# A change to a kernel

A Trainium2 kernel in Tile for eight cores. Each change is traced through the code before it is run; then its result is given, and at the end why.

## The inputs

From the reference program:

~~~python
kernel_name = 'mk_audio_tower_d1_tok_audfeat512_r4_d92cd5'
~~~

The reference program's inputs, by name, type and shape, before any split over the cores:

~~~text
x: bfloat16 [16, 750, 128]
L0_tok_W1: bfloat16 [128, 512]
L0_tok_b1: bfloat16 [512]
L0_tok_W2: bfloat16 [512, 512]
L0_tok_b2: bfloat16 [512]
L0_tok_W3: bfloat16 [512, 1]
L0_tok_b3: bfloat16 [1]
L0_attn_gamma: bfloat16 [128]
L0_attn_beta: bfloat16 [128]
L0_attn_wq1: bfloat16 [512, 128]
L0_attn_wqd: bfloat16 [512, 3]
L0_attn_wk1: bfloat16 [512, 128]
L0_attn_wkd: bfloat16 [512, 3]
L0_attn_wv1: bfloat16 [512, 128]
L0_attn_wvd: bfloat16 [512, 3]
L0_attn_wout: bfloat16 [128, 512]
L0_ffn_gate_w: bfloat16 [128, 16]
L0_ffn_w1: bfloat16 [16, 128, 512]
L0_ffn_b1: bfloat16 [16, 512]
L0_ffn_w2: bfloat16 [16, 512, 128]
L0_ffn_b2: bfloat16 [16, 128]
L0_ffn_sw1: bfloat16 [128, 512]
L0_ffn_sb1: bfloat16 [512]
L0_ffn_sw2: bfloat16 [512, 128]
L0_ffn_sb2: bfloat16 [128]
~~~

## The kernel

This version passes the check below.

~~~python
import math
import numpy as np
import concourse.bass as bass
import concourse.tile as tile
from concourse import mybir
from concourse.kernels.custom_comms.mesh import tile_mesh_allgather_device, tile_mesh_alltoall_device
F32 = mybir.dt.float32
F16 = mybir.dt.float16
I32 = mybir.dt.int32
BF16 = mybir.dt.bfloat16
ALU = mybir.AluOpType
ACT = mybir.ActivationFunctionType
AX = mybir.AxisListType
P = 125
GROUPS = [list(range(8))]
EPS = 1e-5
K = 15
NIT = 5
OFF = [0, 125, 375]
POFF = [0, 375, 625]
def input_shard_spec():
    return {"x": (("core_a", "core_b", "hbm"), None, None)}
def _bf16(a):
    import ml_dtypes
    return np.ascontiguousarray(np.asarray(a, np.float32).astype(ml_dtypes.bfloat16))
def kernel(tc, ins, outs):
    nc = tc.nc
    out = outs[0]
    V, S, G, T = nc.vector, nc.scalar, nc.gpsimd, nc.tensor
    def inl(name, arr):
        return nc.inline_tensor(arr, name=name)
    c_ident = inl("c_ident", _bf16(np.eye(128)))
    c_ident16 = inl("c_ident16", np.eye(128).astype(np.float16))
    c_f32 = np.zeros((P, 2 * P + 375 + 1), np.float32)
    c_f32[:, 0:P] = np.triu(np.ones((P, P)), 1)
    c_f32[:, P:2 * P] = 1.0
    c_f32[:, 2 * P:2 * P + 375] = -np.arange(375)
    c_f32[:, 2 * P + 375] = -0.5
    c_f32 = inl("c_f32", c_f32)
    slopes = [2.0 ** -(i + 1) for i in range(8)]
    j = np.arange(375)
    sel = np.zeros((128, 4, 375), np.float32)
    for par in range(2):
        for hh in range(4):
            sl = slopes[2 * hh + par]
            b = 64 * par
            sel[b + hh, hh] = 1.0
            sel[b + 4 + hh, hh] = 1.0
            sel[b + 8, hh] = sl
            sel[b + 9, hh] = sl
            sel[b + 10, hh] = sl * (j // 128 * 128)
            sel[b + 11, hh] = sl * (j % 128)
    c_sel = inl("c_sel", _bf16(sel))
    mc = np.zeros((P, 3, 128), np.float32)
    for ic in range(3):
        i = ic * P + np.arange(P)
        for b in (0, 64):
            mc[:, ic, b + 8] = -(i // 128 * 128)
            mc[:, ic, b + 9] = -(i % 128)
            mc[:, ic, b + 10] = 1
            mc[:, ic, b + 11] = 1
    c_m = inl("c_m", _bf16(mc))
    cm4 = np.zeros((128, 4, P), np.float32)
    g, a = np.arange(64)[:, None], np.arange(P)[None, :]
    for b in (0, 64):
        cm4[b:b + 64, 0] = (a // 2 == g)
        cm4[b:b + 64, 1] = np.where(a < 2 * g, -1e30, 0.0)
        cm4[b:b + 64, 2] = (a == 2 * g + 1)
        cm4[b:b + 64, 3] = np.where(a == 2 * g, -1e30, 0.0)
    c_mask = inl("c_mask", _bf16(cm4))
    c_k = inl("c_k", _bf16(np.broadcast_to(np.concatenate([np.repeat(np.arange(K) + 1, 48), np.ones(P)]), (P, 48 * K + P))))
    pm = np.zeros((P, 3, 3, P), np.float32)
    for t in range(375):
        pm[t % P, t // P, t % 3, t // 3] = 1.0
    c_perm = inl("c_perm", pm.astype(np.float16))
    c_iota = inl("c_iota", np.broadcast_to(np.arange(64) + 1.0, (P, 64)).astype(np.float16))
    c_tri = inl("c_tri", _bf16(np.triu(np.ones((P, P)), 1)))
    bs = np.zeros((128, 2), np.float32)
    bs[:64, 0] = 1.0
    bs[64:, 1] = 1.0
    c_bs = inl("c_bs", bs)
    with tc.tile_pool(name="cst", bufs=1) as cst, tc.tile_pool(name="work", bufs=2) as wk, \
            tc.tile_pool(name="att", bufs=2) as at, \
            tc.tile_pool(name="ps", bufs=4, space=bass.MemoryType.PSUM) as ps, \
            tc.tile_pool(name="ps2", bufs=2, space=bass.MemoryType.PSUM) as ps2:
        def p1(shape, dt=F32):
            return ps.tile(shape, dt, name="p1", tag="p1")
        def p2(shape, dt=F32):
            return ps2.tile(shape, dt, name="p2", tag="p2")
        def row(ap):
            flat = ap[:] if len(ap.shape) == 1 else ap[:, :].flatten()
            return flat.rearrange("(r c) -> r c", c=128)
        rows_a = cst.tile([12, 128], BF16, name="rows_a")
        nc.scalar.dma_start(out=rows_a[0:4, :], in_=row(ins["L0_tok_b1"]))
        x_sb = cst.tile([P, 2, 6, 128], BF16, name="x_sb")
        nc.sync.dma_start(out=x_sb[:, 0], in_=ins["x"][0].rearrange("(p k) c -> p k c", k=6))
        nc.scalar.dma_start(out=rows_a[4:8, :], in_=row(ins["L0_tok_b2"]))
        ident = cst.tile([128, 128], BF16, name="ident")
        nc.sync.dma_start(out=ident[:], in_=c_ident[:, :])
        nc.scalar.dma_start(out=rows_a[8:12, :], in_=row(ins["L0_tok_W3"]))
        w1t = cst.tile([128, 512], BF16, name="w1t")
        nc.sync.dma_start(out=w1t[:], in_=ins["L0_tok_W1"][:, :])
        one1 = wk.tile([1, 8], F32, name="one1", bufs=1)
        V.memset(one1[:], 0.0)
        S.activation(one1[:], one1[:], ACT.Gelu)
        nc.sync.dma_start(out=x_sb[:, 1], in_=ins["x"][1].rearrange("(p k) c -> p k c", k=6))
        w2t = cst.tile([128, 4, 512], BF16, name="w2t")
        nc.sync.dma_start(out=w2t[:], in_=ins["L0_tok_W2"][:, :].rearrange("(k p) d -> p k d", p=128))
        wq_n, wd_n = [], []
        ident16 = cst.tile([128, 128], F16, name="ident16")
        for t in "qkv":
            w = cst.tile([128, 4, 128], BF16, name=f"w{t}n")
            nc.sync.dma_start(out=w[:], in_=ins[f"L0_attn_w{t}1"][:, :].rearrange("(k p) c -> p k c", p=128))
            wq_n.append(w)
            d = cst.tile([128, 4, 3], BF16, name=f"w{t}dn")
            nc.sync.dma_start(out=d[:], in_=ins[f"L0_attn_w{t}d"][:, :].rearrange("(k p) c -> p k c", p=128))
            wd_n.append(d)
            if t == "q":
                nc.sync.dma_start(out=ident16[:], in_=c_ident16[:, :])
        b3 = cst.tile([P, 1], BF16, name="b3")
        nc.sync.dma_start(out=b3[:], in_=ins["L0_tok_b3"][:].rearrange("(a b) -> a b", a=1).broadcast_to((P, 1)))
        cf = cst.tile([P, 2 * P + 376], F32, name="cf")
        nc.sync.dma_start(out=cf[:], in_=c_f32[:, :])
        stri, ones, negio, mhalf = cf[:, 0:P], cf[:, P:2 * P], cf[:, 2 * P:2 * P + 375], cf[:, 2 * P + 375:2 * P + 376]
        rows_b = cst.tile([70, 128], BF16, name="rows_b")
        r = 0
        where = {}
        for key in ("L0_attn_gamma", "L0_attn_beta", "L0_ffn_sb1", "L0_ffn_b1"):
            n = math.prod(ins[key].shape) // 128
            nc.sync.dma_start(out=rows_b[r:r + n, :], in_=row(ins[key]))
            where[key] = 12 + r
            r += n
        wo_n = cst.tile([128, 512], BF16, name="wo_n")
        nc.sync.dma_start(out=wo_n[:], in_=ins["L0_attn_wout"][:, :])
        selt = cst.tile([128, 4, 375], BF16, name="selt")
        nc.sync.dma_start(out=selt[:], in_=c_sel[:, :, :])
        cmask = cst.tile([128, 4, P], BF16, name="cmask")
        nc.sync.dma_start(out=cmask[:], in_=c_mask[:, :, :])
        Mt = [cst.tile([P, 3, 128], BF16, name=f"Mt{b}") for b in range(2)]
        for b in range(2):
            nc.sync.dma_start(out=Mt[b][:], in_=c_m[:, :, :])
        gw = cst.tile([128, 16], BF16, name="gw")
        nc.sync.dma_start(out=gw[:], in_=ins["L0_ffn_gate_w"][:, :])
        sw1 = cst.tile([128, 512], BF16, name="sw1")
        nc.sync.dma_start(out=sw1[:], in_=ins["L0_ffn_sw1"][:, :])
        sw2 = cst.tile([128, 4, 128], BF16, name="sw2")
        nc.sync.dma_start(out=sw2[:], in_=ins["L0_ffn_sw2"][:, :].rearrange("(k p) c -> p k c", p=128))
        bb2 = cst.tile([17, 128], BF16, name="bb2")
        nc.sync.dma_start(out=bb2[0:16, :], in_=ins["L0_ffn_b2"][:, :])
        nc.sync.dma_start(out=bb2[16:17, :], in_=ins["L0_ffn_sb2"][:].rearrange("(a b) -> a b", a=1))
        kio = cst.tile([P, 48 * K + P], BF16, name="kio")
        nc.sync.dma_start(out=kio[:], in_=c_k[:, :])
        onesb = kio[:, 48 * K:]
        perm = cst.tile([P, 3, 3, P], F16, name="perm")
        nc.sync.dma_start(out=perm[:], in_=c_perm[:, :, :, :])
        iotaX = cst.tile([P, 64], F16, name="iotaX")
        nc.sync.dma_start(out=iotaX[:], in_=c_iota[:, :])
        tri = cst.tile([P, P], BF16, name="tri")
        nc.sync.dma_start(out=tri[:], in_=c_tri[:, :])
        bsel = cst.tile([128, 2], F32, name="bsel")
        nc.sync.dma_start(out=bsel[:], in_=c_bs[:, :])
        tk_cm = tc.tile_pool(name="tok", bufs=1)
        tk = tk_cm.__enter__()
        cols = cst.tile([128, 82], F32, name="cols")
        w3c = cst.tile([128, 4], BF16, name="w3c")
        where["L0_tok_b1"], where["L0_tok_b2"] = 0, 4
        def cols_a():
            pc = p1([128, 12], BF16)
            T.transpose(pc[:], rows_a[:], ident[:12, :12])
            V.tensor_copy(cols[:, 0:12], pc[:])
            V.tensor_copy(w3c[:], pc[:, 8:12])
        def cols_b():
            pc = p1([128, 70], BF16)
            T.transpose(pc[:], rows_b[:], ident[:70, :70])
            V.tensor_copy(cols[:, 12:82], pc[:])
        def col(key, i):
            r0 = where[key]
            return cols[:, r0 + i:r0 + i + 1]
        D = tk.tile([P, 3, 375], F32, name="D")
        for ic in range(3):
            G.iota(D[:, ic, :], pattern=[[1, 375]], base=-ic * P, channel_multiplier=-1, allow_small_or_imprecise_dtypes=True)
            G.affine_select(D[:, ic, :], D[:, ic, :], pattern=[[-1, 375]], compare_op=ALU.is_ge, fill=-3.0e38,
                            base=ic * P, channel_multiplier=1)
        tab = cst.tile([P, 8, 750], F32, name="tab")
        for h in range(8):
            for ic in range(3):
                w = (ic + 1) * P
                G.tensor_scalar(tab[:, h, OFF[ic]:OFF[ic] + w], D[:, ic, 0:w], slopes[h], 1.0, ALU.mult, ALU.mult)
        xT = tk.tile([128, 2, 6, P], BF16, name="xT")
        xneg = tk.tile([P, 2, 6, 128], BF16, name="xneg")
        h1 = tk.tile([128, 4, 1500], F16, name="h1")
        h2 = tk.tile([128, 4, 1500], F16, name="h2")
        xTf = xT[:].rearrange("p b k c -> p (b k c)")
        def transp_x(b):
            pt = p2([128, 2, 1024], BF16)
            for k in range(6):
                T.transpose(pt[:, k // 3, (k % 3) * 128:(k % 3) * 128 + P], x_sb[:, b, k, :], ident[:P, :P])
            for h in range(2):
                V.tensor_copy(xT[:, b, 3 * h:3 * h + 3, :], pt[:, h, 0:384].rearrange("p (k c) -> p k c", c=128)[:, :, 0:P])
            V.tensor_scalar(xneg[:, b], x_sb[:, b], -1.0, None, ALU.mult)
        def layer1(b, d):
            pm = p2([128, 2, 512])
            for q in range(2):
                T.matmul(pm[:, q, 0:375], w1t[:, d * 128:(d + 1) * 128], xTf[:, b * 750 + q * 375: b * 750 + q * 375 + 375])
            S.activation(h1[:, d, b * 750:(b + 1) * 750].rearrange("p (q c) -> p q c", q=2), pm[:, :, 0:375], ACT.Gelu,
                         bias=col("L0_tok_b1", d))
        def layer2(b, d):
            pm = p2([128, 2, 512])
            for k in range(4):
                for q in range(2):
                    T.matmul(pm[:, q, 0:375], w2t[:, k, d * 128:(d + 1) * 128],
                             h1[:, k, b * 750 + q * 375: b * 750 + q * 375 + 375], start=(k == 0), stop=(k == 3))
            S.activation(h2[:, d, b * 750:(b + 1) * 750].rearrange("p (q c) -> p q c", q=2), pm[:, :, 0:375], ACT.Gelu,
                         bias=col("L0_tok_b2", d))
        pzs = {}
        def zpart(b, d):
            if d == 0:
                pzs[b] = p1([P, 6])
            for k in range(6):
                T.matmul(pzs[b][:, k:k + 1], h2[:, d, b * 750 + k * P: b * 750 + (k + 1) * P], w3c[:, d:d + 1],
                         start=(d == 0 and k == 0), stop=(d == 3), skip_group_check=True)
        wT = {t: cst.tile([128, 3, 512], F16, name=f"wT{t}") for t in "qkv"}
        woT = cst.tile([128, 4, 128], BF16, name="woT")
        def fold():
            for ti, t in enumerate("qkv"):
                for tap in range(3):
                    fo = wk.tile([128, 4, 128], F16, name="fo", tag="fo", bufs=3)
                    for k in range(4):
                        V.tensor_scalar(fo[:, k, :], wq_n[ti][:, k, :], wd_n[ti][:, k, tap:tap + 1],
                                        0.125 if t == "q" else 1.0, ALU.mult, ALU.mult)
                    yield
                    pt = p1([128, 512], F16)
                    for k in range(4):
                        T.transpose(pt[:, k * 128:(k + 1) * 128], fo[:, k, :], ident16[:])
                    V.tensor_copy(wT[t][:, tap, :], pt[:])
                    yield
            pt = p1([128, 512], BF16)
            for k in range(4):
                T.transpose(pt[:, k * 128:(k + 1) * 128], wo_n[:, k * 128:(k + 1) * 128], ident[:])
            V.tensor_copy(woT[:].rearrange("p k c -> p (k c)"), pt[:])
            yield
        b3h = cst.tile([P, 1], F32, name="b3h")
        V.tensor_scalar(b3h[:], b3[:], 0.5, None, ALU.mult)
        h0 = cst.tile([P, 2, 3, 128], F32, name="h0")
        xnT = cst.tile([128, 2, 377], F16, name="xnT")
        V.memset(xnT[:, :, 0:2], 0.0)
        mv = cst.tile([P, 2, 3, 2], F32, name="mv")
        rstd = cst.tile([P, 2, 3], F32, name="rstd")
        vv = cst.tile([P, 2, 3], F32, name="vv")
        def rsqrt_b(b, mul, add):
            V.tensor_scalar(vv[:, b], mv[:, b, :, 1], mul, add, ALU.mult, ALU.add)
            G.tensor_tensor(rstd[:, b], vv[:, b], mhalf.broadcast_to((P, 3)), ALU.pow)
        def resample(b):
            pz = pzs[b]
            imp = wk.tile([P, 6], F32, name="imp")
            S.activation(imp[:], pz[:], ACT.Tanh, bias=b3h[:], scale=0.5)
            if b:
                S.activation(one1[:], one1[:], ACT.Exp)
            V.tensor_scalar(imp[:], imp[:], 0.5, 0.5 + 1e-5, ALU.mult, ALU.add)
            rs = wk.tile([P, 1], F32, name="rs")
            V.reduce_sum(rs[:], imp[:], axis=AX.X)
            pp = p1([P, 2])
            T.matmul(pp[:, 0:1], stri, rs[:])
            T.matmul(pp[:, 1:2], ones, rs[:])
            cs = wk.tile([P, 7], F32, name="cs")
            V.tensor_copy(cs[:, 0:1], pp[:, 0:1])
            V.tensor_tensor_scan(cs[:, 1:7], ones[:, 0:6], imp[:], cs[:, 0:1], ALU.mult, ALU.add)
            sc = wk.tile([P, 1], F32, name="sc")
            V.reciprocal(sc[:], pp[:, 1:2])
            V.tensor_scalar(cs[:], cs[:], sc[:], 375.0, ALU.mult, ALU.mult)
            yield
            px = p1([P, 3, 128])
            first = True
            for k in range(7):
                u = wk.tile([P, 375], F16, name="u", bufs=4)
                (G if b and k in (2, 5) else V).tensor_scalar(u[:], negio, cs[:, k:k + 1], 1.0, ALU.add, ALU.min)
                C = wk.tile([P, 375], F16, name="C", bufs=6)
                if k % 2 or b:
                    S.activation(C[:], u[:], ACT.Relu)
                else:
                    V.tensor_scalar(C[:], u[:], 0.0, None, ALU.max)
                for n in range(3):
                    cc = C[:, n * P:(n + 1) * P]
                    if k > 0:
                        T.matmul(px[:, n, :], cc, x_sb[:, b, k - 1, :], start=first, stop=(k == 6), skip_group_check=True)
                        first = False
                    if k < 6:
                        T.matmul(px[:, n, :], cc, xneg[:, b, k, :], start=first, stop=False, skip_group_check=True)
                        first = False
                yield
            (S.copy if b else V.tensor_copy)(h0[:, b], px[:])
            if b:
                yield
            for n in range(3):
                st = wk.tile([P, 6], F32, name="st")
                V.bn_stats(st[:], h0[:, b, n, :])
                V.bn_aggr(mv[:, b, n, :], st[:])
            rsqrt_b(b, 1.0 + EPS, EPS * EPS + EPS)
            yield
            for n in range(3):
                xn = wk.tile([P, 128], F16, name="xn")
                V.tensor_scalar(xn[:], h0[:, b, n, :], mv[:, b, n, 0:1], rstd[:, b, n:n + 1], ALU.subtract, ALU.mult)
                pt = p1([128, P], F16)
                T.transpose(pt[:], xn[:], ident16[:P, :P])
                o = xnT[:, b, 2 + n * P:2 + (n + 1) * P]
                if b:
                    S.activation(o, pt[:], ACT.Identity, bias=col("L0_attn_beta", 0), scale=col("L0_attn_gamma", 0))
                else:
                    V.tensor_scalar(o, pt[:], col("L0_attn_gamma", 0), col("L0_attn_beta", 0), ALU.mult, ALU.add)
                yield
        def steps(g, n=1):
            for _ in range(n):
                next(g, None)
        def drain(*gs):
            gs = list(gs)
            while gs:
                for g in list(gs):
                    try:
                        next(g)
                    except StopIteration:
                        gs.remove(g)
        zw = wk.tile([128, 512], BF16, name="zw", bufs=1)
        V.memset(zw[:], 0.0)
        def warm(n):
            pw = p2([128, 2, 512])
            for i in range(n):
                T.matmul(pw[:, i % 2, :], zw[:, 0:128], zw[:])
        warm(8)
        fo = fold()
        transp_x(0)
        cols_a()
        for d in range(4):
            layer1(0, d)
            if d == 1:
                transp_x(1)
        for d in range(4):
            layer2(0, d)
            steps(fo, 3)
            if d:
                zpart(0, d - 1)
        layer1(1, 0)
        zpart(0, 3)
        rs0 = resample(0)
        steps(rs0)
        cols_b()
        for d in range(1, 4):
            layer1(1, d)
            steps(fo, 3)
        steps(rs0, 2)
        for d in range(4):
            layer2(1, d)
            if d:
                zpart(1, d - 1)
            steps(rs0, 3)
        drain(rs0)
        zpart(1, 3)
        drain(fo)
        warm(8)
        h3 = cst.tile([P, 2, 3, 128], F32, name="h3")
        qks, vts, PTs, Rs = {}, {}, {}, {}
        def qkv(b):
            qk = at.tile([128, 2, 4, 375], F16, name="qk", tag="qk")
            qks[b] = qk
            for d in range(4):
                for ti, t in enumerate("qk"):
                    pm = p1([128, 375])
                    for tap in range(3):
                        T.matmul(pm[:], wT[t][:, tap, d * 128:(d + 1) * 128], xnT[:, b, tap:tap + 375],
                                 start=(tap == 0), stop=(tap == 2))
                    S.copy(qk[:, ti, d, :], pm[:])
                    yield
            vt = at.tile([P, 3, 8, 65], F16, name="vt")
            vts[b] = vt
            V.memset(vt[:, :, :, 64:65], 1.0)
            for jc in range(3):
                pm = p1([P, 512])
                for tap in range(3):
                    T.matmul(pm[:], xnT[:, b, tap + jc * P: tap + (jc + 1) * P], wT["v"][:, tap, :],
                             start=(tap == 0), stop=(tap == 2))
                S.copy(vt[:, jc, :, 0:64], pm[:].rearrange("p (h c) -> p h c", c=64))
                yield
        def smax(b):
            qk = qks[b]
            mx = wk.tile([P, 3, 8], F32, name="mxs")
            for hp in range(4):
                for ic in range(3):
                    w = (ic + 1) * P
                    if b:
                        pss = [p1([P, w])[:] for _ in range(2)]
                    else:
                        pair = p2([P, 2, 512])
                        pss = [pair[:, par, 0:w] for par in range(2)]
                    for par in range(2):
                        sl = slice(64 * par, 64 * par + 64)
                        T.matmul(pss[par], qk[sl, 0, hp, ic * P:(ic + 1) * P], qk[sl, 1, hp, 0:w])
                    for par in range(2):
                        h = 2 * hp + par
                        junk = at.tile([P, 375], F32, name="junk")
                        V.tensor_tensor_reduce(junk[:, 0:w], pss[par], tab[:, h, OFF[ic]:OFF[ic] + w], scale=1.0,
                                               scalar=-3.0e38, op0=ALU.add, op1=ALU.max, accum_out=mx[:, ic, h:h + 1])
                    yield
            ng = wk.tile([P, 3, 8], F32, name="ng")
            V.tensor_scalar(ng[:], mx[:], -1.0, None, ALU.mult)
            R = at.tile([128, 375], BF16, name="R")
            Rs[b] = R
            for par in range(2):
                hs = slice(par, 8, 2)
                hi = Mt[b][:, :, 64 * par:64 * par + 4]
                V.tensor_copy(hi, ng[:, :, hs])
                V.tensor_tensor(Mt[b][:, :, 64 * par + 4:64 * par + 8], ng[:, :, hs], hi, ALU.subtract)
            for ic in range(3):
                pt = p1([128, P], BF16)
                T.transpose(pt[:], Mt[b][:, ic, :], ident[:P, :P])
                V.tensor_copy(R[:, ic * P:(ic + 1) * P], pt[:])
            yield
        def expo(b):
            qk, R = qks[b], Rs[b]
            PT = at.tile([P, 8, 750], F16, name="PT", tag="PT")
            PTs[b] = PT
            sls = [slice(0, 64), slice(64, 128)]
            for hp in range(4):
                for blk in ((0,), (1, 2)):
                    pm = p2([P, 2, 512])
                    for jc in blk:
                        i0 = jc * P
                        w = 375 - i0
                        o = POFF[jc] - POFF[blk[0]]
                        for par in range(2):
                            T.matmul(pm[:, par, o:o + w], qk[sls[par], 1, hp, i0:i0 + P], qk[sls[par], 0, hp, i0:375],
                                     start=(jc < 2), stop=False, skip_group_check=True)
                        for par in range(2):
                            T.matmul(pm[:, par, o:o + w], selt[sls[par], hp, i0:i0 + P], R[sls[par], i0:375], start=False, stop=False,
                                     skip_group_check=True)
                        for m in range(2):
                            for par in range(2):
                                T.matmul(pm[:, par, o:o + P], cmask[sls[par], 2 * m, :], cmask[sls[par], 2 * m + 1, :], start=False,
                                         stop=(m == 1), skip_group_check=True)
                    S.activation(PT[:, 2 * hp:2 * hp + 2, POFF[blk[0]]:POFF[blk[0]] + 375], pm[:, :, 0:375], ACT.Exp)
                    yield
        ons, oTs = {}, {}
        def heads(b, ic, a):
            PT, vt = PTs[b], vts[b]
            if a == 0:
                ons[b, ic] = wk.tile([P, 8, 64], F16, name="on", bufs=4)
            on = ons[b, ic]
            po = p1([P, 4, 65])
            for hh in range(4):
                h = 4 * a + hh
                for jc in range(ic + 1):
                    o = POFF[jc] + (ic - jc) * P
                    T.matmul(po[:, hh, :], PT[:, h, o:o + P], vt[:, jc, h, :], start=(jc == 0), stop=(jc == ic))
            rc = wk.tile([P, 4], F32, name="rc", bufs=3)
            V.reciprocal(rc[:], po[:, :, 64])
            V.tensor_tensor(on[:, 4 * a:4 * a + 4, :], po[:, :, 0:64], rc[:].unsqueeze(2).broadcast_to((P, 4, 64)), ALU.mult)
        def tail(b, ic):
            onf = ons[b, ic][:].rearrange("p h c -> p (h c)")
            pt = p1([128, 4, 128], F16)
            for k in range(4):
                T.transpose(pt[:, k, 0:P], onf[:, k * 128:(k + 1) * 128], ident16[:P, :P])
            oT = wk.tile([128, 4, P], F16, name="oT", bufs=3)
            oTs[b, ic] = oT
            S.copy(oT[:], pt[:, :, 0:P])
        def proj(b, ic):
            pr = p1([P, 128])
            for k in range(4):
                T.matmul(pr[:], oTs[b, ic][:, k, :], woT[:, k, :], start=(k == 0), stop=(k == 3))
            V.tensor_tensor(h3[:, b, ic, :], pr[:], h0[:, b, ic, :], ALU.add)
            st = wk.tile([P, 6], F32, name="st")
            V.bn_stats(st[:], h3[:, b, ic, :])
            V.bn_aggr(mv[:, b, ic, :], st[:])
            V.tensor_scalar(vv[:, b, ic:ic + 1], mv[:, b, ic, 1:2], 1.0, EPS, ALU.mult, ALU.add)
            G.tensor_tensor(rstd[:, b, ic:ic + 1], vv[:, b, ic:ic + 1], mhalf, ALU.pow)
            G.tensor_copy(h316[:, b, ic, :], h3[:, b, ic, :])
        def gate(b, ic):
            c = 3 * b + ic
            V.tensor_scalar(x3[:, c, :], h3[:, b, ic, :], mv[:, b, ic, 0:1], rstd[:, b, ic:ic + 1], ALU.subtract, ALU.mult)
            pt = p1([128, P], F16)
            T.transpose(pt[:], x3[:, c, :], ident16[:P, :P])
            S.copy(x3T[:, c * P:(c + 1) * P], pt[:])
            yield
            pl = p1([P, 16])
            last["logit"] = T.matmul(pl[:], x3T[:, c * P:(c + 1) * P], gwn[:])
            V.tensor_reduce(nmx[:, c:c + 1], pl[:], AX.X, ALU.min)
            last["exp"] = S.activation(ex[:, c, :], pl[:], ACT.Exp, bias=nmx[:, c:c + 1], scale=-1.0, accum_out=sm[:, c:c + 1])
            yield
        def finish(b):
            bs = slice(3 * b, 3 * b + 3)
            V.reciprocal(rsm[:, bs], sm[:, bs])
            V.tensor_tensor(prob[:, bs], ex[:, bs], rsm[:, bs].unsqueeze(2).broadcast_to((P, 3, 16)), ALU.mult)
            V.tensor_scalar(key[:P].rearrange("p e c -> p c e")[:, bs], prob[:, bs], 2.0 ** 20, 2.0 ** 20 - 1, ALU.mult, ALU.min)
            G.tensor_copy(p16[:, :, :, b], prob[:, bs])
        h316 = cst.tile([P, 2, 3, 128], F16, name="h316")
        x3T = cst.tile([128, 750], F16, name="x3T")
        x3 = cst.tile([P, 6, 128], F16, name="x3")
        gwn = cst.tile([128, 16], BF16, name="gwn")
        V.tensor_scalar(gwn[:], gw[:], -1.0, None, ALU.mult)
        nmx = cst.tile([P, 6], F32, name="nmx")
        ex = cst.tile([P, 6, 16], F32, name="ex")
        sm = cst.tile([P, 6], F32, name="sm")
        rsm = cst.tile([P, 6], F32, name="rsm")
        prob = cst.tile([P, 6, 16], F32, name="prob")
        key = cst.tile([128, 16, 6], I32, name="key")
        V.memset(key[:], 0)
        p16 = cst.tile([P, 3, 16, 2], F16, name="p16")
        last = {}
        ordered = tc.manual_schedule(engines={mybir.EngineType.PE, mybir.EngineType.DVE, mybir.EngineType.Activation})
        ordered.__enter__()
        rs1, q0, s0, q1, s1 = resample(1), qkv(0), smax(0), qkv(1), smax(1)
        def run(text):
            gens = {"r": rs1, "q": q0, "s": s0, "Q": q1, "S": s1}
            for ch in text:
                if ch in gens:
                    steps(gens[ch])
        run("r qq rrr s rr s rr q s q r s q r s q r r r s q s q s q s q")
        tk_cm.__exit__(None, None, None)
        mo_cm = tc.tile_pool(name="moe", bufs=1)
        mo = mo_cm.__enter__()
        ew1 = mo.tile([128, 16, 512], BF16, name="ew1")
        ew2 = mo.tile([128, 16, 4, 128], BF16, name="ew2")
        for e4 in range(4):
            sl = slice(4 * e4, 4 * e4 + 4)
            nc.sync.dma_start(out=ew1[:, sl], in_=ins["L0_ffn_w1"][sl].rearrange("e c h -> c e h"))
            nc.sync.dma_start(out=ew2[:, sl].rearrange("p e k c -> p (e k) c"),
                              in_=ins["L0_ffn_w2"][sl].rearrange("e (k p) c -> p (e k) c", p=128))
        run("s q s Q s q Q s Q s Q s Q")
        e0, e1 = expo(0), expo(1)
        for ch in "eSQeSQSeSQeSQSeSQeSQSeSQeSSS":
            if ch == "e":
                steps(e0)
            else:
                run(ch)
        drain(q0, s0, q1, s1, rs1, e0)
        gs = {(b, ic): gate(b, ic) for b in range(2) for ic in range(3)}
        E = lambda: steps(e1)
        H, R, J, N = heads, tail, proj, lambda b, ic: steps(gs[b, ic])
        E(); H(0, 0, 0); E(); H(0, 0, 1); E(); H(0, 1, 0); R(0, 0); E(); H(0, 1, 1); J(0, 0); E(); H(0, 2, 0); R(0, 1); N(0, 0)
        E(); H(0, 2, 1); J(0, 1); N(0, 0); E(); H(1, 0, 0); R(0, 2); N(0, 1); E(); H(1, 1, 0); J(0, 2); N(0, 1); H(1, 2, 0); H(1, 0, 1)
        N(0, 2); R(1, 0); H(1, 1, 1); N(0, 2); J(1, 0); R(1, 1); H(1, 2, 1); finish(0); J(1, 1); N(1, 0); R(1, 2); N(1, 0); N(1, 1)
        J(1, 2); N(1, 1); N(1, 2); N(1, 2); finish(1)
        drain(e1)
        ordered.__exit__(None, None, None)
        allk = cst.tile([128, 8, 12], I32, name="allk")
        tile_mesh_alltoall_device(tc, allk[:], key[:].rearrange("p (s e) c -> p s (e c)", s=8), replica_groups=GROUPS)
        def hidden(w, bias_cols, dt):
            hT = at.tile([128, 4, 750], dt, name="hT", tag="PT")
            for d in range(4):
                pm = p2([128, 2, 512])
                for q in range(2):
                    T.matmul(pm[:, q, 0:375], w[:, d * 128:(d + 1) * 128], x3T[:, q * 375:(q + 1) * 375])
                S.activation(hT[:, d, :].rearrange("p (q c) -> p q c", q=2), pm[:, :, 0:375], ACT.Gelu_apprx_tanh, bias=bias_cols(d))
            return hT
        def shared():
            with tc.issue_after(last["logit"].ins), tc.issue_after(last["exp"].ins):
                hT = hidden(sw1[:], lambda d: col("L0_ffn_sb1", d), BF16)
            accs.append(p2([P, 2, 512]))
            acc = accs[0]
            yield
            for b in range(2):
                for n in range(3):
                    o = acc[:, b, n * 128:(n + 1) * 128]
                    with tc.issue_after(last["count"].ins):
                        for k in range(4):
                            T.matmul(o, hT[:, k, b * 375 + n:(b + 1) * 375:3], sw2[:, k, :], start=(n == 0 and k == 0), stop=False,
                                     skip_group_check=True)
                        for m in range(3):
                            T.matmul(o, perm[:, m, n, :], h316[:, b, m, :], start=False, stop=False, skip_group_check=True)
                    yield
        accs = []
        sh = shared()
        steps(sh, 1)
        dig = cst.tile([P, NIT, 2, 48], BF16, name="dig")
        di = cst.tile([P, NIT, 2, 48], I32, name="di")
        def digit(j):
            V.tensor_scalar(di[:, j].rearrange("p e (r c) -> p e r c", c=6), allk[:P].rearrange("p r (e c) -> p e r c", e=2),
                            16 - 4 * j, 15, ALU.logical_shift_right, ALU.bitwise_and)
            V.tensor_copy(dig[:, j], di[:, j])
        kb = kio[:, 0:48 * K].rearrange("p (k q) -> p k q", q=48)
        digit(0)
        v = [dig[:, 0, e, :] for e in range(2)]
        nks = {}
        for it in range(NIT):
            for e in range(2):
                cm = wk.tile([P, K, 48], BF16, name=f"cm{e}")
                V.tensor_tensor(cm[:], v[e].unsqueeze(1).broadcast_to((P, K, 48)), kb, ALU.is_ge)
                pk = p1([P, K, 6])
                for q in range(8):
                    last["count"] = T.matmul(pk[:], onesb, cm[:, :, 6 * q:6 * q + 6], start=(q == 0), stop=(q == 7))
                if e == 0 and it < NIT - 1:
                    digit(it + 1)
                nk0 = wk.tile([P, K], F32, name=f"nk0{e}")
                V.tensor_reduce(nk0[:], pk[:], AX.X, ALU.add)
                ge = wk.tile([P, K], F32, name=f"ge{e}")
                nk = wk.tile([P, 1], F32, name=f"nk{e}")
                nks[e] = nk
                V.tensor_scalar(ge[:], nk0[:], 375.0, None, ALU.is_ge, ALU.add, accum_out=nk[:])
                if it < NIT - 1:
                    vd = wk.tile([P, 48], BF16, name=f"vd{e}")
                    V.tensor_scalar(vd[:], v[e], nk[:], 32.0, ALU.subtract, ALU.mult)
                    vn = wk.tile([P, 48], BF16, name=f"vn{e}")
                    V.tensor_tensor(vn[:], vd[:], dig[:, it + 1, e, :], ALU.add)
                    v[e] = vn[:]
                steps(sh, 1)
        drain(sh)
        acc = accs[0]
        mk = cst.tile([128, 8, 12], BF16, name="mk")
        V.memset(mk[:], 0.0)
        for e in range(2):
            V.tensor_scalar(mk[:P, :, 6 * e:6 * e + 6], v[e].rearrange("p (r c) -> p r c", c=6), nks[e][:], 0.0, ALU.subtract, ALU.is_ge)
        mask = cst.tile([128, 8, 12], BF16, name="mask")
        tile_mesh_alltoall_device(tc, mask[:], mk[:], replica_groups=GROUPS)
        def fill(n, ins):
            with tc.issue_after(ins.ins):
                warm(n)
        fill(5, last["count"])
        mr = mask[:P].rearrange("p r (q n) -> p n (r q)", n=3)
        pp = p1([P, 3, 32])
        T.matmul(pp[:], tri[:], mr, start=True, stop=False, skip_group_check=True)
        T.matmul(pp[:, 1:3, :], onesb, mr[:, 0:1, :].broadcast_to((P, 2, 32)), start=False, stop=False, skip_group_check=True)
        T.matmul(pp[:, 2, :], onesb, mr[:, 1, :], start=False, stop=True, skip_group_check=True)
        posm = cst.tile([P, 3, 32, 2], F16, name="posm")
        for n in range(3):
            V.scalar_tensor_tensor(posm[:, n], pp[:, n].unsqueeze(2).broadcast_to((P, 32, 2)), 1.0,
                                   mr[:, n].unsqueeze(2).broadcast_to((P, 32, 2)), ALU.add, ALU.mult)
        pn = p1([P, 32])
        for n in range(3):
            last["pn"] = T.matmul(pn[:], onesb, mr[:, n, :], start=(n == 0), stop=(n == 2))
        fill(4, last["pn"])
        cnt = cst.tile([P, 1], F32, name="cnt")
        V.tensor_reduce(cnt[:], pn[:], AX.X, ALU.max)
        cnti = cst.tile([P, 1], I32, name="cnti")
        V.tensor_copy(cnti[:], cnt[:])
        most = nc.values_load(cnti[0:1, 0:1], min_val=0, max_val=375)
        toks, Ss = {}, {}
        def onehot(g):
            Sg = mo.tile([P, 3, 8, 64], F16, name="Sg", bufs=2)
            Ss[g] = Sg
            io = iotaX[:].rearrange("p (s u) -> p s u", u=2).unsqueeze(1).broadcast_to((P, 8, 32, 2))
            for n in range(3):
                V.tensor_tensor(Sg[:, n].rearrange("p q (s u) -> p q s u", u=2),
                                posm[:, n, 8 * g:8 * g + 8].unsqueeze(2).broadcast_to((P, 8, 32, 2)), io, ALU.is_equal)
        def dispatch(g):
            pd = p2([128, 2, 512])
            Sv = Ss[g][:].rearrange("p n (e b) s -> p n b e s", b=2)
            pv_ = pd[:, 0, :].rearrange("p (e b s) -> p b e s", e=4, b=2)
            for b in range(2):
                for n in range(3):
                    T.matmul(pv_[:, b], x3[:, 3 * b + n, :], Sv[:, n, b], start=(b == 0 and n == 0), stop=(n == 2), skip_group_check=True)
            tok = mo.tile([128, 4, 128], F16, name="tok", bufs=2)
            toks[g] = tok
            V.tensor_copy(tok[:].rearrange("p e s -> p (e s)"), pd[:, 0, :])
        STs, scs, hhs, ys = {}, {}, {}, {}
        def slots_t(e):
            ps_ = p1([128, 377])
            Sv = Ss[e // 4][:].rearrange("p n (e b) s -> p n e (b s)", b=2)
            for n in range(3):
                T.matmul(ps_[:, n * P:(n + 1) * P], Sv[:, n, e % 4], ident16[:P, :P], start=(n == 0), stop=False, skip_group_check=True)
                T.matmul(ps_[:, 375:377], Sv[:, n, e % 4], p16[:, n, e, :], start=False, stop=(n == 2), skip_group_check=True)
            ST = mo.tile([128, 375], F16, name="ST", bufs=4)
            STs[e] = ST
            V.tensor_copy(ST[:], ps_[:, 0:375])
            j2 = wk.tile([128, 2], F32, name="j2")
            sc = wk.tile([128, 1], F32, name="scr", bufs=4)
            scs[e] = sc
            V.tensor_tensor_reduce(j2[:], ps_[:, 375:377], bsel[:], scale=1.0, scalar=0.0, op0=ALU.mult, op1=ALU.add, accum_out=sc[:])
        def ffn1(e):
            ph = p1([128, 4, 128])
            hh = mo.tile([128, 4, 128], BF16, name="hh", bufs=3)
            hhs[e] = hh
            for d in range(4):
                T.matmul(ph[:, d, :], ew1[:, e, d * 128:(d + 1) * 128], toks[e // 4][:, e % 4, :])
            for d in range(4):
                S.activation(hh[:, d, :], ph[:, d, :], ACT.Gelu_apprx_tanh, bias=col("L0_ffn_b1", 4 * e + d))
        def ffn2(e):
            py = p1([128, 128])
            for k in range(4):
                T.matmul(py[:], hhs[e][:, k, :], ew2[:, e, k, :], start=(k == 0), stop=(k == 3))
            y = mo.tile([128, 128], BF16, name="y", bufs=4)
            ys[e] = y
            V.tensor_scalar(y[:], py[:], scs[e][:], None, ALU.mult)
        def combine(e):
            for n in range(3):
                for b in range(2):
                    sl = slice(64 * b, 64 * b + 64)
                    T.matmul(acc[:, b, n * 128:(n + 1) * 128], STs[e][sl, n::3], ys[e][sl, :], start=False, stop=(e == 15),
                             skip_group_check=True)
        onehot(0)
        dispatch(0)
        onehot(1)
        gt16 = cst.tile([P, 6, 17], F16, name="gt16")
        gT = cst.tile([17, 750], F16, name="gT")
        for e in range(16):
            slots_t(e)
            ffn1(e)
            if e >= 1:
                ffn2(e - 1)
            if e >= 3 and e % 2:
                combine(e - 3)
                combine(e - 2)
            if e % 4 == 2 and e // 4 < 3:
                dispatch(e // 4 + 1)
            if e % 4 == 3 and e // 4 < 2:
                onehot(e // 4 + 2)
            if e == 5:
                V.memset(gt16[:], 1.0)
                V.tensor_tensor(gt16[:, :, 0:16], mask[:P].rearrange("p r (e c) -> p c (r e)", e=2), prob[:], ALU.mult)
                for b in range(2):
                    pg = p1([17, 3, 128], F16)
                    for n in range(3):
                        T.transpose(pg[:, n, 0:P], gt16[:, 3 * b + n, :], ident16[:P, :P])
                    V.tensor_copy(gT[:, b * 375:(b + 1) * 375].rearrange("p (n c) -> p n c", n=3), pg[:, :, 0:P])
            if e == 7:
                for b in range(2):
                    for n in range(3):
                        T.matmul(acc[:, b, n * 128:(n + 1) * 128], gT[:, b * 375 + n:(b + 1) * 375:3], bb2[:], start=False, stop=False,
                                 skip_group_check=True)
        ffn2(15)
        combine(14)
        combine(15)
        fin = [cst.tile([128, 384], BF16, name=f"fin{b}") for b in range(2)]
        every = [at.tile([128, 8, 384], BF16, name=f"every{b}", tag="qk") for b in range(2)]
        outv = out[:, :, :].rearrange("(r b) (p n) d -> b p r (n d)", b=2, n=3)
        for b in range(2):
            V.memset(fin[b][:], 0.0)
        for b in range(2):
            S.copy(fin[b][:P], acc[:, b, 0:384])
        with tc.If(most > 64):
            gr = cst.tile([P, 3, 32], F16, name="gr")
            V.scalar_tensor_tensor(gr[:], posm[:, :, :, 0], 64.0, p16[:].rearrange("p n e b -> p n (e b)"), ALU.is_gt, ALU.mult)
            pg = p1([P, 3, 32])
            for n in range(3):
                for m in range(3):
                    T.matmul(pg[:, n, :], perm[:, m, n, :], gr[:, m, :], start=(m == 0), stop=(m == 2))
            grs = cst.tile([P, 3, 32], F32, name="grs")
            V.tensor_copy(grs[:], pg[:])
            accx = cst.tile([P, 2, 384], F32, name="accx")
            for b in range(2):
                V.tensor_copy(accx[:, b], acc[:, b, 0:384])
            for e in range(16):
                hT = hidden(ew1[:, e, :], lambda d: col("L0_ffn_b1", 4 * e + d), BF16)
                for b in range(2):
                    for n in range(3):
                        py = p1([P, 128])
                        for k in range(4):
                            T.matmul(py[:], hT[:, k, b * 375 + n:(b + 1) * 375:3], ew2[:, e, k, :], start=(k == 0), stop=(k == 3))
                        o = accx[:, b, n * 128:(n + 1) * 128]
                        V.scalar_tensor_tensor(o, py[:], grs[:, n, 2 * e + b:2 * e + b + 1], o, ALU.mult, ALU.add)
            for b in range(2):
                V.tensor_copy(fin[b][:P], accx[:, b])
        with tc.collective(replica_groups=GROUPS, shared_outs=[every[0][:], every[1][:]], sems=2) as cc:
            for b in range(2):
                cc.remote_dma_broadcast_einops(every[b][:], fin[b][:], remote_sem=cc.sems[b], repeat="R p f -> S p R f")
            for b in range(2):
                cc.wait_inc(cc.sems[b], 16, acquire=[every[b][:]])
        for b in range(2):
            for q in range(2):
                (nc.sync, nc.scalar)[q].dma_start(out=outv[b][:, 4 * q:4 * q + 4], in_=every[b][:P, 4 * q:4 * q + 4])
        mo_cm.__exit__(None, None, None)
~~~

## The check

Each version is built for the chip and then run in the instruction-level simulator with its race detector on. The run must end, and the outputs must be finite and agree with the reference within bounds. A version can fail by a data race, a semaphore race, a deadlock, NaN or inf, wrong values, a read of memory that it has not written, or a refusal by the build. The simulator fills memory that was never written with NaN and refuses most reads of bytes that still belong to an earlier tile. Tile gives a tile its slot at its first write; tiles of one tag take their slots in the order in which the code first writes them, while other ready work may be reordered; a deadlock over slots is found when the kernel is built. The race detector takes semaphore waits and drains, with what follows from them, as order. Queue order serves between TensorE's matmuls and transposes, except in the row-tile case below; on another engine it does not order a compute instruction's write after an earlier compute instruction's read, whatever the distance. It also counts as data races, when nothing orders them, two engines on one PSUM bank and 32-partition quadrant, reads included; two matmuls from different row tiles of one tiling mode into one bank and quadrant; and two Pool instructions in which different Q7 cores both read or both write the same 16 partitions, the cores being counted from each operand's start partition. A wait on an engine's compute instruction covers its earlier compute instructions. Most reads of SBUF or PSUM bytes last written under another tensor's name are refused, padding included.

## Change 1, to the kernel above

~~~diff
--- before.py
+++ after.py
@@ -268,19 +268,27 @@
             sc = wk.tile([P, 1], F32, name="sc")
             V.reciprocal(sc[:], pp[:, 1:2])
             V.tensor_scalar(cs[:], cs[:], sc[:], 375.0, ALU.mult, ALU.mult)
+            us, Cs = [], []
+            for k in range(7):
+                u = wk.tile([P, 375], F16, name="u", bufs=7)
+                V.tensor_scalar(u[:], negio, cs[:, k:k + 1], 1.0, ALU.add, ALU.min)
+                us.append(u)
+                if not b:
+                    Cs.append(wk.tile([P, 375], F16, name="C", bufs=7))
+                    (S.activation(Cs[k][:], u[:], ACT.Relu) if k % 2 else V.tensor_scalar(Cs[k][:], u[:], 0.0, None, ALU.max))
             yield
+            if b:
+                for k in range(7):
+                    Cs.append(wk.tile([P, 375], F16, name="C", bufs=7))
+                    S.activation(Cs[k][:], us[k][:], ACT.Relu)
+                    if k in (2, 4):
+                        yield
+                yield
             px = p1([P, 3, 128])
             first = True
             for k in range(7):
-                u = wk.tile([P, 375], F16, name="u", bufs=4)
-                (G if b and k in (2, 5) else V).tensor_scalar(u[:], negio, cs[:, k:k + 1], 1.0, ALU.add, ALU.min)
-                C = wk.tile([P, 375], F16, name="C", bufs=6)
-                if k % 2 or b:
-                    S.activation(C[:], u[:], ACT.Relu)
-                else:
-                    V.tensor_scalar(C[:], u[:], 0.0, None, ALU.max)
                 for n in range(3):
-                    cc = C[:, n * P:(n + 1) * P]
+                    cc = Cs[k][:, n * P:(n + 1) * P]
                     if k > 0:
                         T.matmul(px[:, n, :], cc, x_sb[:, b, k - 1, :], start=first, stop=(k == 6), skip_group_check=True)
                         first = False
@@ -511,7 +519,7 @@
             for ch in text:
                 if ch in gens:
                     steps(gens[ch])
-        run("r qq rrr s rr s rr q s q r s q r s q r r r s q s q s q s q")
+        run("r qq r qq r ss r rrr q ss rrrr qr ss r qq ss q rrr ss qq ss")
         tk_cm.__exit__(None, None, None)
         mo_cm = tc.tile_pool(name="moe", bufs=1)
         mo = mo_cm.__enter__()
@@ -522,7 +530,7 @@
             nc.sync.dma_start(out=ew1[:, sl], in_=ins["L0_ffn_w1"][sl].rearrange("e c h -> c e h"))
             nc.sync.dma_start(out=ew2[:, sl].rearrange("p e k c -> p (e k) c"),
                               in_=ins["L0_ffn_w2"][sl].rearrange("e (k p) c -> p (e k) c", p=128))
-        run("s q s Q s q Q s Q s Q s Q")
+        run("QQ s QQ")
         e0, e1 = expo(0), expo(1)
         for ch in "eSQeSQSeSQeSQSeSQeSQSeSQeSSS":
             if ch == "e":
~~~

### Trace

1. The diff, in order.
 - Hunk 1, `resample(b)`: all seven `u` tiles are now written by V before the first `yield`. Tag `u` goes from bufs=4 to 7 and tag `C` from 6 to 7. For b=0 each `C` is written beside its `u`. For b=1 the seven `C` tiles are written by S after the first yield, with further yields after k=2, after k=4 and at the end. The Pool arm `(G if b and k in (2, 5) else V)` goes. The matmuls read `Cs[k]`.
 - Hunk 2: the first `run` text, which steps rs1, q0 and s0 before `tk_cm.__exit__`.
 - Hunk 3: the second `run` text becomes `"QQ s QQ"`.

2. Operands in hunk 1. `V.tensor_scalar(u[:], negio, cs[:, k:k + 1], 1.0, ALU.add, ALU.min)` is the same V form that k=0 used before. All its operands are SBUF and start at partition 0. `ACT.Relu` from fp16 SBUF to fp16 SBUF is the earlier S form. `cs` is written in full by V just above. Both forms are legal, and every byte read has a writer under its own name.

3. Do seven slots suffice, or does an eighth tile wait on a matmul that has not been issued?
 - rs0: `u` k=0 takes slot 0, k=3 slot 3 and k=6 slot 6. `C` does the same. Nothing needs an eighth slot before the matmuls.
 - rs1: its first `u` needs a slot whose reader was rs0's C write. Its first `C` needs a slot whose readers were rs0's matmuls. `drain(rs0)` puts all of these earlier in the code.
 - No later tile writes these tags, so there is no cycle. The matmuls index `Cs[k]` after all seven appends in both branches.

4. Yields of rs1: one after the `u` tiles, two at k=2 and k=4, one after the `C` tiles, seven in the matmul loop, one after `S.copy`, one after `rsqrt_b` and three for `xn`. That makes 16. The r's in the new text run 1, 2, 3, 4, 7, 11, 12, 13, 16, so the sixteenth writes the last third of `xnT[:, 1]`. `xneg` is last read at step 11. `tk_cm.__exit__` therefore follows every access to the tok pool, and `Q` finds `xnT` complete.

5. Does any smax step get ahead of its qk columns? In q0, projections for d end at step 2d+2.
 - The q counts before each `ss` are 4, 5, 6, 8, 9 and 11.
 - The s pairs are (1,2) hp0; (3,4) hp0 and hp1; (5,6) hp1; (7,8) hp2; (9,10) hp2 and hp3; (11,12) hp3.
 - Their needs are 2, 4, 4, 6, 8 and 8, all met.
 - The lone `s` of the second text is step 13, which sets `Rs[0]`, so `expo(0)` finds it at its first step.

6. Batch 1: four Q steps precede the loop, so d=0 and d=1 are issued. S1 to S3 use hp0 and need 2. S4 follows Q6 and needs 4. S7 comes after Q8 and needs 6. S10 comes after Q10 and needs 8. The loop holds seven Q, making 11, and 13 S. No `qks[1]` lookup comes before its creation.

7. PSUM. `px` holds one of four p1 slots from rs1 step 5 to the `S.copy` of step 12. Between them the text issues two q steps, two p1 tiles in all, each evacuated by its own `S.copy`. smax(0) uses p2 pairs. Even strict rotation would not return to `px`'s slot in that window. The bank total stays at 4 + 2×2 = 8.

8. SBUF space. Growth is three `u` and one `C`, each 750 B padded to 768, so 3072 B. That is large enough to add up, with each tile rounded to 32 B per partition.
 - cst, from `rows_a` to `w3c`: x_sb 3072, w2t 4096, w1t 1024, wq/wk/wv 3072, cf 2528, selt 3008, perm 2272, kio 1696, Mt 1536 and the rest give 28640.
 - cst continued: `tab` 24000, `wT` 9216, `woT` 1024, `b3h` 32, `h0` 3072, `xnT` 1536, mv/rstd/vv 128 and `h3` 3072 bring it to 70720. `h316` 1536, `x3T` 1504, `x3` 1536, gate and key tiles 1472 bring it to 76768. `allk` 384, `dig` 960, `di` 1920, mk and mask 384, `posm` 384, cnt pair 64, `gt16` 224, `gT` 1504, `fin` 1536, `gr` 192, `grs` 384 and `accx` 3072 bring it to 87776.
 - work, after the change: u 5376, C 5376, cm 5760, on 4096, fo 3072, oT 3072, zw 1024, xn 512, and the small tiles 2432. The sum is 30720.
 - att: qk 2×6144 (the `every` tiles set the size), PT 2×12000, vt 2×3136, junk 2×1504, R 2×768. The sum is 47104.
 - moe: ew1 16384, ew2 16384, Sg 6144, ST 3072, hh 3072, tok 2048, y 1024. The sum is 48128. The tok pool, 34600 B or so, is closed by then and smaller.

9. Total: 87776 + 30720 + 47104 + 48128 = 213728 B. The Trainium skill's SBUF page gives 224 KiB active per partition less 16 KiB of descriptor scratch, about 208 KiB, which is 212992 B. The old version stood at 213728 − 3072 = 210656, so it fit with 2336 B to spare. The new one is 736 B over. Could an overlap of pools save it? cst, work and att are opened by one `with` and stay open past `moe`, whose exit is the last line, so all four coexist.

10. How firm is that margin? The rounding adds some bytes to the small tiles, and the limit is stated as approximate. Anything further that the builder or the mesh collectives keep in SBUF is not printed and could only push the total up.

11. Weighing. Schedule order, slots, PSUM and operands all close in steps 2 to 7, so no race, hang or wrong value is expected. The only fault found is space: the growth exceeds the room left, and it would be met at the build, before anything runs. The forecast is a refusal for lack of SBUF, with doubt because the overrun is only 736 B. Should it fit, the riskiest new access is the seven `C` tiles alive at once, closed by their seven slots.

Verdict before the run: the build refuses it (chance of passing: 40 in 100).

### Result

The version was refused by the build.

~~~text
ValueError: Not enough space for pool "moe" with 47 kb per partition, max_allocated=0 in MemoryType.SB. There was 46.125 kb per partition left
Pool allocated at kernel.py:585
~~~

## Trying a fix

Steps 8 and 9 found it: `moe` needs 47 kb, their 48128 B, but 46.125 kb, or 47232 B, is left; the shortfall is 896 B, not 736. A repair must free that; this one keeps the seven `u` slots, and b=1 writes all seven before any `C`. Space in `tok` is reused by `moe`.

~~~diff
--- before.py
+++ after.py
@@ -271,5 +271,5 @@
             us, Cs = [], []
             for k in range(7):
-                u = wk.tile([P, 375], F16, name="u", bufs=7)
+                u = tk.tile([P, 375], F16, name="u", bufs=7)
                 V.tensor_scalar(u[:], negio, cs[:, k:k + 1], 1.0, ALU.add, ALU.min)
                 us.append(u)
~~~

`work` loses 7×768 = 5376 B, so 52608 B stand free for `moe`'s 48128. `tok` grows to about 40000 B and fits there too. The last `u` is read by S at rs1 step 4, before `tk_cm.__exit__`. The new risk is `ew1` or `ew2` landing on `u` bytes, but each waits for their last use, as it does over `xneg`. A fault elsewhere in the new step order remains possible; steps 3 to 7 argue against it. Chance of passing: 87 in 100.

The patched version passed the check.

The run confirms that the space fault is gone and that the new step order passes in the simulator; the patched version was not run on a chip. The patch cures the fault by placement: all seven `u` slots and the whole of the change's reordering stay. Only the pool of `u` changes, so whatever `moe` tile falls on its bytes has to wait for their last use. No other printed line needs mending.

## Why change 1 failed

A pool fits only in what the pools still open around it leave. `mo_cm = tc.tile_pool(name="moe", bufs=1)` opens while `cst`, `work` and `att` are held, whereas `tok` has already given its bytes back. Before the change the smaller `bufs` counts of `u` and `C` kept the sum under the limit, by 2176 B; the four added slots took 3072 B.

On a chip. The build refuses this version, so no program exists and nothing reaches a chip.

The trace in hindsight. The forecast was right, and steps 8 and 9 decided it; the `moe` sum of 48128 B agrees with the message. Step 9: "The new one is 736 B over" is false; the true figure is 896 B, and step 11 repeats the 736. Its "2336 B to spare" is then also 160 B too high: 2176. All the printed tiles recount to the trace's sums, so the 160 B lie outside them, and step 10's doubt is settled in the direction it named. Step 4: "`xneg` is last read at step 11" is false; its last read is k=5, at step 10, and the conclusion stands. The result settles the 208 KiB figure only to within those 160 B.

To carry over. When a change raises `bufs` in a pool that stays open, add up every pool open at the same time and compare the growth with the room left for the last one opened. A tile created after a pool opens and last used before that pool's exit can be counted in that shorter-lived pool instead, if the pool still fits.
